# Hybrid block: layer norms, causal attention, expert mixture, state-space layer

A Trainium2 kernel in raw Bass, and a series of changes to it. Each change is traced through the code, then its result is given.

The kernel programs each engine's stream by hand and orders the engines with semaphores. In `attention`, `pe` projects each unit's queries and keys into two `misc` PSUM banks; `act` copies them out as the high parts `qs` and `ks`, and `dve` subtracts to get the low parts. For each head, `slots` runs twelve score chunks: `pe` multiplies, `act` takes the exponential into `probs`, `pool` zeroes the entries whose key comes after the query in the eight diagonal chunks, and `pe` multiplies by the values one slot later. Preparation of the next unit is spread over the same slots, and `fills` lists, for each use of a `misc` bank, the semaphore count at which the bank is free again.

## The inputs

The reference program's inputs, by name, type and shape:

~~~text
L0_attn_a_x: float32 [2, 1024, 128]
L0_attn_a_W_qk: float32 [128, 2048]
L0_attn_a_W_out: float32 [1024, 128]
L0_attn_b_W_in: float32 [128, 512]
L0_attn_b_b_in: float32 [512]
L0_attn_b_conv_w: float32 [256, 3]
L0_attn_b_conv_b: float32 [256]
L0_attn_b_W_dt: float32 [256, 64]
L0_attn_b_b_dt: float32 [64]
L0_attn_b_W_B: float32 [256, 64]
L0_attn_b_b_B: float32 [64]
L0_attn_b_W_C: float32 [256, 64]
L0_attn_b_b_C: float32 [64]
L0_attn_b_W_si: float32 [64, 256]
L0_attn_b_b_si: float32 [256]
L0_attn_b_D: float32 [256]
L0_attn_b_W_out: float32 [256, 128]
L0_attn_b_b_out: float32 [128]
L0_ffn_gate_w: float32 [128, 16]
L0_ffn_gate_b: float32 [16]
L0_ffn_shared_wg: float32 [128, 64]
L0_ffn_shared_wu: float32 [128, 64]
L0_ffn_shared_wd: float32 [64, 128]
L0_ffn_experts_wg: float32 [16, 128, 64]
L0_ffn_experts_wu: float32 [16, 128, 64]
L0_ffn_experts_wd: float32 [16, 64, 128]
~~~

## The kernel

This version passes the check below. Parts that the changes do not touch are left out, as marked.

~~~python
from contextlib import ExitStack
import concourse.bass as bass
from concourse import mybir
FP32 = mybir.dt.float32
F32R = mybir.dt.float32r
BF16 = mybir.dt.bfloat16
I32 = mybir.dt.int32
ALU = mybir.AluOpType
ACT = mybir.ActivationFunctionType
AX = mybir.AxisListType
P = 128
BATCH, SEQ, D = 2, 1024, 128
TOKENS = BATCH * SEQ
TILES = TOKENS // P
BANK = 512
GROUPS = TOKENS // BANK
PER = BANK // P
EPS = 1e-5
HEADS, DH = 16, 64
PAIRS = HEADS // 2
QT = SEQ // P
BETA = DH ** -0.5
MASKED = -3.0e38
EXPERTS, INTER = 16, 64
STEPS = EXPERTS // 2 + 1
INNER, STATE, TAPS = 256, 64, 3
def wait(eng, sem, value):
    if not isinstance(value, int) or value > 0:
        eng.wait_ge(sem, value)
def bcast(ap, n):
    return ap.unsqueeze(2).to_broadcast([ap.shape[0], ap.shape[1], n])
class Scope:
    def __init__(self, nc, tag):
        self.nc, self.tag, self.stack = nc, tag, ExitStack()
# ... lines 35 to 37 left out
    def __exit__(self, *a):
        return self.stack.__exit__(*a)
    def sb(self, name, shape, dt=FP32):
        return self.stack.enter_context(self.nc.sbuf_tensor(f"{self.tag}_{name}", shape, dt))
    def ps(self, name, n=1):
        banks = [self.stack.enter_context(self.nc.psum_tensor(f"{self.tag}_{name}{i}", [P, BANK], FP32))
                 for i in range(n)]
        return banks if n > 1 else banks[0]
    def sem(self, name):
        return self.stack.enter_context(self.nc.semaphore(f"{self.tag}_{name}"))
def layernorm_transposed(nc, tag, k, residual=None, load=None):
    with Scope(nc, tag) as s:
        tp = s.ps("tp", GROUPS)
# ... lines 51 to 61 left out
        def grp(t, n):
            return t[:, n * PER:(n + 1) * PER, :]
        def cols(t, n):
            return t[:, n * PER:(n + 1) * PER]
        with nc.Block() as block:
            if load:
                @block.sync
                def _(sp):
                    load(sp, x_loaded)
            @block.vector
            def _(dve):
                for n in range(GROUPS):
                    if load:
                        dve.wait_ge(x_loaded[n], 16)
                    dve.reduce_sum(cols(tot, n), grp(k.x, n), AX.X).then_inc(summed, 1)
                dve.wait_ge(summed, GROUPS)
                dve.tensor_scalar(mean[:, :], tot[:, :], 1.0 / D, None, ALU.mult).then_inc(meaned, 1)
                dve.wait_ge(meaned, 1)
                for n in range(GROUPS):
                    dve.tensor_tensor(grp(k.xn, n), grp(k.x, n), bcast(cols(mean, n), D),
                                      ALU.subtract).then_inc(centred, 1)
                for n in range(GROUPS):
                    dve.wait_ge(squared, n + 1)
                    dve.reduce_sum(cols(tot, n), grp(sq, n), AX.X).then_inc(summed, 1)
                dve.wait_ge(summed, 2 * GROUPS)
                dve.tensor_scalar(var[:, :], tot[:, :], 1.0 / D, EPS, ALU.mult, ALU.add).then_inc(varied, 1)
                dve.wait_ge(rooted, 1)
                dve.reciprocal(rstd[:, :], sd[:, :]).then_inc(inverted, 1)
                dve.wait_ge(inverted, 1)
                for n in range(GROUPS):
                    dve.tensor_tensor(grp(k.xn, n), grp(k.xn, n), bcast(cols(rstd, n), D),
                                      ALU.mult).then_inc(normed, 1)
                for n in range(GROUPS):
                    dve.wait_ge(high, n + 1)
                    c = slice(n * BANK, (n + 1) * BANK)
                    dve.tensor_tensor(k.xlo[:, c], tp[n][:, :], k.xhi[:, c].bitcast(FP32),
                                      ALU.subtract).then_inc(low, 1)
                if residual is not None:
                    dve.wait_ge(normed, GROUPS)
                    dve.tensor_tensor(residual[:, :, :], k.x[:, :, :], k.xn[:, :, :], ALU.add)
            @block.scalar
            def _(act):
                for n in range(GROUPS):
                    act.wait_ge(centred, n + 1)
                    act.activation(grp(sq, n), grp(k.xn, n), ACT.Square).then_inc(squared, 1)
                act.wait_ge(varied, 1)
                act.activation(sd[:, :], var[:, :], ACT.Sqrt).then_inc(rooted, 1)
                for n in range(GROUPS):
                    act.wait_ge(transposed, n + 1)
                    act.activation(k.xhi[:, n * BANK:(n + 1) * BANK], tp[n][:, :], ACT.Copy).then_inc(high, 1)
            @block.tensor
            def _(pe):
                for n in range(GROUPS):
                    pe.wait_ge(normed, n + 1)
                    for j in range(PER):
                        last = pe.transpose(tp[n][:, j * P:(j + 1) * P], k.xn[:, n * PER + j, :], k.ident[:, :])
                    last.then_inc(transposed, 1)
HALF = QT // 2
SCORE_CHUNKS = [(j, j, HALF) for j in range(HALF)] + [(j, max(j, HALF), QT) for j in range(QT)]
NCHUNK = len(SCORE_CHUNKS)
CHUNK_AT = [P * sum(b - a for _, a, b in SCORE_CHUNKS[:c]) for c in range(NCHUNK + 1)]
DIAGONAL = [c for c, (j, a, _) in enumerate(SCORE_CHUNKS) if a == j]
FIRST_HALF_STEPS = HALF
MAX_CHUNKS = [(i, 0, i + 1) for i in range(HALF)]
for _i in range(HALF, QT):
    MAX_CHUNKS += [(_i, 0, HALF), (_i, HALF, _i + 1)]
NMAX = len(MAX_CHUNKS)
MAX_PER_STEP = [1, 1, 1, 1, 1, 2, 2, 2, 1, 0, 0, 0]
MAX_FIRST = [sum(MAX_PER_STEP[:c]) for c in range(NCHUNK)]
PROJ_STEPS = [0, 2, 4, 6]
KNAT_STEPS = [2, 5]
MROW_STEP = 9
PROLOGUE_FILLS = 7
BODY_FILLS = [5, 3, 5, 3]
def attention(nc, k, w_qk):
    with Scope(nc, "at") as s:
        def four(name):
            return [[s.sb(f"{name}{u}{l}", [P, SEQ], F32R) for l in range(2)] for u in range(2)]
# ... lines 140 to 142 left out
        k_t = s.sb("k_t", [P, SEQ])
        w_raw = s.sb("w_raw", [P, 2, P])
        w_hi = s.sb("w_hi", [P, 2, P], F32R)
        w_lo = s.sb("w_lo", [P, 2, P], F32R)
        inv = s.sb("inv", [P, 2, BANK])
        row_max = s.sb("row_max", [P, 2, QT])
        half_max = s.sb("half_max", [P, 2, QT - HALF, 2])
        neg_block = s.sb("neg_block", [QT, QT, P])
        maskb = s.sb("maskb", [P, P], BF16)
        identb = s.sb("identb", [P, P], BF16)
        max_ps, sc_ps, out_ps, misc = s.ps("max", 2), s.ps("sc", 2), s.ps("out", 2), s.ps("misc", 2)
        consts, rows_set, pool_turns = s.sem("consts"), s.sem("rows_set"), s.sem("pool_turns")
        w_loaded, w_split = s.sem("w_loaded"), s.sem("w_split")
        proj_ready, knat_ps_ready = s.sem("proj_ready"), s.sem("knat_ps_ready")
        hi_done, lo_done, dup_done = s.sem("hi_done"), s.sem("lo_done"), s.sem("dup_done")
        kt_done, knat_done = s.sem("kt_done"), s.sem("knat_done")
        max_ready, max_taken = s.sem("max_ready"), s.sem("max_taken")
        row_max_done, row_max_t, mrow_done = s.sem("row_max_done"), s.sem("row_max_t"), s.sem("mrow_done")
        scores_ready, exp_done, masked = s.sem("scores_ready"), s.sem("exp_done"), s.sem("masked")
        av_done, ln_done = s.sem("av_done"), s.sem("ln_done")
        inv_done, out_used = s.sem("inv_done"), s.sem("out_used")
        wq_view = w_qk.rearrange("d (a c) -> d a c", a=2)
        def rows(l):
            return slice(DH * l, DH * l + DH)
        def fill_no(slot, i):
            return i if slot < 0 else PROLOGUE_FILLS + sum(BODY_FILLS[:slot]) + i
        def bank_of(slot, i):
            return fill_no(slot, i) % 2
        def fills(p):
            def unit_proj(slot, unit):
                return [(slot, i, lo_done, 8 * unit + 2 * i + 2) for i in range(4)]
            def unit_knat(slot, first, unit):
                return [(slot, first + i, knat_done, 2 * unit + i + 1) for i in range(2)]
            if p is None:
                return unit_proj(-1, 0) + unit_knat(-1, 4, 0) + [(-1, 6, mrow_done, 1)]
            found = unit_proj(0, 2 * p + 1) + [(0, 4, mrow_done, 4 * p + 2)]
            found += unit_knat(1, 0, 2 * p + 1) + [(1, 2, mrow_done, 4 * p + 3)]
            more = not is_last(p)
            found += (unit_proj(2, 2 * p + 2) if more else []) + [(2, 4, mrow_done, 4 * p + 4)]
            return found + (unit_knat(3, 0, 2 * p + 2) + [(3, 2, mrow_done, 4 * p + 5)] if more else [])
        def wait_fill_free(eng, p, slot, i):
            first = isinstance(p, int) and p == 0
            before = [] if slot < 0 else fills(None) if first else fills(p - 1)
            own = fills(None) if slot < 0 else fills(p)
            own = own[:[f[:2] for f in own].index((slot, i))]
            bank = bank_of(slot, i)
            for s_, i_, sem, value in reversed(before + own):
                if bank_of(s_, i_) == bank:
                    eng.wait_ge(sem, value)
                    break
            return bank
        def slots(emit, eng):
            for kk in range(4):
                emit(0, kk)
            with eng.Fori(1, PAIRS - 1) as p:
                for kk in range(4):
                    emit(p, kk)
            for kk in range(4):
                emit(PAIRS - 1, kk)
        def is_last(p, kk=3):
            return isinstance(p, int) and p == PAIRS - 1 and kk >= 3
        def next_unit(p, kk):
            return 2 * p + (1 if kk < 2 else 2)
        def no_prep(p, kk):
            return isinstance(p, int) and p == PAIRS - 1 and kk >= 2
        with nc.Block() as block:
            @block.sync
            def _(sp):
                def load_w(p):
                    wait(sp, w_split, 2 * p)
                    sp.dma_start(w_raw[:, :, :], wq_view[:, :, bass.ds(p * P, P)]).then_inc(w_loaded, 16)
                def duplicate(u, unit):
                    sp.wait_ge(hi_done, unit * 8 + 4)
                    for l in range(2):
                        sp.dma_start(q2[u][l][rows(l), :].bitcast(FP32),
                                     qs[u][l][rows(l), :].bitcast(FP32)).then_inc(dup_done, 16)
                    sp.wait_ge(hi_done, unit * 8 + 8)
                    for l in range(2):
                        sp.dma_start(ks[u][l][rows(1 - l), :].bitcast(FP32),
                                     ks[u][l][rows(l), :].bitcast(FP32)).then_inc(dup_done, 16)
                load_w(0)
                duplicate(0, 0)
                def body(p):
                    duplicate(1, 2 * p + 1)
                    if not is_last(p):
                        load_w(p + 1)
                        duplicate(0, 2 * p + 2)
                body(0)
                with sp.Fori(1, PAIRS - 1) as p:
                    body(p)
                body(PAIRS - 1)
                sp.wait_ge(dup_done, 64 * 2 * PAIRS)
            @block.gpsimd
            def _(pool):
                pool.memset(maskb[:, :], 0.0).then_inc(consts, 1)
                pool.memset(identb[:, :], 0.0).then_inc(consts, 1)
                pool.memset(neg_block[:, :, :], 0.0).then_inc(consts, 1)
                for u in range(2):
                    pool.memset(k_nat[u][:, :, 1, :], 1.0).then_inc(consts, 1)
                pool.wait_ge(consts, 5)
                pool.affine_select(out=maskb[:, :], in_=maskb[:, :], compare_op=ALU.is_ge, fill=MASKED,
                                   base=0, pattern=[[-1, P]], channel_multiplier=1).then_inc(consts, 1)
                pool.affine_select(out=identb[:, :], in_=identb[:, :], compare_op=ALU.not_equal, fill=1.0,
                                   base=0, pattern=[[-1, P]], channel_multiplier=1).then_inc(consts, 1)
                pool.affine_select(out=neg_block[:, :, :], in_=neg_block[:, :, :], compare_op=ALU.not_equal,
                                   fill=-1.0, base=0, pattern=[[-1, QT], [0, P]],
                                   channel_multiplier=1).then_inc(consts, 1)
                def split_w(p):
                    pool.wait_ge(w_loaded, 16 * (p + 1))
                    wait(pool, proj_ready, 8 * p)
                    pool.sem_inc(pool_turns, 1)
                    pool.tensor_copy(w_hi[:, :, :], w_raw[:, :, :]).then_inc(w_split, 1)
                    pool.wait_ge(w_split, 2 * p + 1)
                    pool.sem_inc(pool_turns, 1)
                    pool.tensor_tensor(w_lo[:, :, :], w_raw[:, :, :], w_hi[:, :, :].bitcast(FP32),
                                       ALU.subtract).then_inc(w_split, 1)
                split_w(0)
                def slot(p, kk):
                    h = 4 * p + kk
                    if kk == 1 and not is_last(p):
                        split_w(p + 1)
                    for c in DIAGONAL:
                        pool.wait_ge(exp_done, NCHUNK * h + c + 1)
                        pool.sem_inc(pool_turns, 1)
                        v = probs[:, CHUNK_AT[c]:CHUNK_AT[c] + P]
                        pool.affine_select(out=v, in_=v, compare_op=ALU.is_ge, fill=0.0, base=0,
                                           pattern=[[1, P]], channel_multiplier=-1).then_inc(masked, 1)
                slots(slot, pool)
            @block.scalar
            def _(act):
                def proj_half(p, slot_no, u, unit, i):
                    bank = bank_of(slot_no, i)
                    act.wait_ge(proj_ready, 4 * unit + i + 1)
                    c = slice((i % 2) * BANK, (i % 2 + 1) * BANK)
                    if i >= 2:
                        act.activation(k_t[:, c], misc[bank][:, :], ACT.Copy).then_inc(kt_done, 1)
                    dst = qs if i < 2 else ks
                    for l in range(2):
                        act.activation(dst[u][l][rows(l), c], misc[bank][rows(l), :], ACT.Copy)\
                           .then_inc(hi_done, 1)
                def knat_half(p, slot_no, u, unit, i):
                    bank = bank_of(slot_no, i)
                    act.wait_ge(knat_ps_ready, 2 * unit + (i % 4) + 1)
                    act.activation(k_nat[u][:, HALF * (i % 4):HALF * (i % 4 + 1), 0::2, :],
                                   misc[bank][:, :].rearrange("p (t l d) -> p t l d", t=HALF, l=2),
                                   ACT.Copy).then_inc(knat_done, 1)
                def invert(g, l, half):
                    act.wait_ge(av_done, NCHUNK * g + (NCHUNK if half else FIRST_HALF_STEPS))
                    act.activation(inv[rows(l), half, :], out_ps[half][rows(1 - l), :], ACT.Ln).then_inc(ln_done, 1)
                    act.wait_ge(ln_done, 2 * g + half + 1)
                    act.activation(inv[rows(l), half, :], inv[rows(l), half, :], ACT.Exp, scale=-1.0)\
                       .then_inc(inv_done, 1)
                act.preload_act_table_set("natural_log_exp_and_others")
                for i in range(4):
                    proj_half(0, -1, 0, 0, i)
                for i in range(2):
                    bank = bank_of(-1, 4 + i)
                    act.wait_ge(knat_ps_ready, i + 1)
                    act.activation(k_nat[0][:, HALF * i:HALF * (i + 1), 0::2, :],
                                   misc[bank][:, :].rearrange("p (t l d) -> p t l d", t=HALF, l=2),
                                   ACT.Copy).then_inc(knat_done, 1)
                def slot(p, kk):
                    h = 4 * p + kk
                    zero = isinstance(p, int) and p == 0
                    for c in range(NCHUNK):
                        act.wait_ge(scores_ready, NCHUNK * h + c + 1)
                        if not (zero and kk == 0):
                            act.wait_ge(av_done, NCHUNK * (h - 1) + c + 1)
                        a, b = CHUNK_AT[c], CHUNK_AT[c + 1]
                        bank = (NCHUNK * kk + c) % 2
                        act.activation(probs[:, a:b], sc_ps[bank][:, 0:b - a], ACT.Exp, scale=BETA)\
                           .then_inc(exp_done, 1)
                        if c == 0 and not (zero and kk < 2):
                            invert(h - 2, kk % 2, 1)
                        if c == FIRST_HALF_STEPS and not (zero and kk == 0):
                            invert(h - 1, (kk + 1) % 2, 0)
                        if not no_prep(p, kk):
                            unit, u = next_unit(p, kk), (kk // 2 + 1) % 2
                            if kk % 2 == 0 and c - 1 in PROJ_STEPS:
                                proj_half(p, kk, u, unit, PROJ_STEPS.index(c - 1))
                            if kk % 2 == 1 and c - 1 in KNAT_STEPS:
                                knat_half(p, kk, u, unit, KNAT_STEPS.index(c - 1))
                slots(slot, act)
                invert(4 * PAIRS - 2, 0, 1)
                invert(4 * PAIRS - 1, 1, 0)
                invert(4 * PAIRS - 1, 1, 1)
            @block.vector
            def _(dve):
                for u in range(2):
                    for l in range(2):
                        o = DH * (1 - l)
                        dve.memset(q2[u][l][o:o + DH, :].bitcast(FP32), 0.0).then_inc(rows_set, 1)
                        dve.memset(k2[u][l][o:o + DH, :].bitcast(FP32), 0.0).then_inc(rows_set, 1)
                dve.wait_ge(rows_set, 8)
                for u in range(2):
                    for l in range(2):
                        o = DH * (1 - l)
                        dve.memset(k2[u][l][o:o + QT, :].bitcast(FP32), 1.0).then_inc(rows_set, 1)
                def low_half(p, slot_no, u, unit, i):
                    bank = bank_of(slot_no, i)
                    c = slice((i % 2) * BANK, (i % 2 + 1) * BANK)
                    for l in range(2):
                        dve.wait_ge(hi_done, 8 * unit + 2 * i + l + 1)
                        if i < 2:
                            dst, hi = qs[u][l][rows(1 - l), c], qs[u][l][rows(l), c]
                        else:
                            dst, hi = k2[u][l][rows(l), c], ks[u][l][rows(l), c]
                        dve.tensor_tensor(dst, misc[bank][rows(l), :], hi.bitcast(FP32), ALU.subtract)\
                           .then_inc(lo_done, 1)
                def maxima(h, kk, c):
                    i, a, b = MAX_CHUNKS[c]
                    dst = row_max[:, kk % 2, i:i + 1] if i < HALF else half_max[:, kk % 2, i - HALF, (a > 0):(a > 0) + 1]
                    dve.wait_ge(max_ready, NMAX * h + c + 1)
                    dve.reduce_max(dst, max_ps[(NMAX * kk + c) % 2][:, 0:(b - a) * P], AX.X).then_inc(max_taken, 1)
                def join_maxima(h, kk):
                    dve.wait_ge(max_taken, NMAX * (h + 1))
                    dve.reduce_max(row_max[:, kk % 2, HALF:QT], half_max[:, kk % 2, :, :], AX.X)\
                       .then_inc(row_max_done, 1)
                def max_row(h, p, slot_no, i, u, l):
                    bank = bank_of(slot_no, i)
                    dve.wait_ge(row_max_t, h + 1)
                    o = DH * (1 - l)
                    mt = misc[bank][0:QT, 0:P].unsqueeze(1).to_broadcast([QT, QT, P])
                    dve.tensor_tensor(q2[u][l][o:o + QT, :].rearrange("r (i q) -> r i q", i=QT), mt,
                                      neg_block[:, :, :], ALU.mult)\
                       .then_inc(mrow_done, 1)
                def scale_out(g, p, kk, half):
                    l = kk % 2
                    dve.wait_ge(inv_done, 2 * g + half + 1)
                    at = p * (BATCH * SEQ) + (kk // 2) * SEQ + half * BANK
                    dve.tensor_tensor(k.attn_t[rows(l), bass.ds(at, BANK)], out_ps[half][rows(l), :],
                                      inv[rows(l), half, :], ALU.mult).then_inc(out_used, 1)
                for i in range(4):
                    low_half(0, -1, 0, 0, i)
                for c in range(NMAX):
                    maxima(0, 0, c)
                join_maxima(0, 0)
                dve.wait_ge(consts, 8)
                dve.wait_ge(rows_set, 12)
                max_row(0, 0, -1, 6, 0, 0)
                def slot(p, kk):
                    h = 4 * p + kk
                    zero = isinstance(p, int) and p == 0
                    nk = (kk + 1) % 4
                    for c in range(NCHUNK):
                        if not is_last(p, kk):
                            for m in range(MAX_FIRST[c], MAX_FIRST[c] + MAX_PER_STEP[c]):
                                maxima(h + 1, nk, m)
                        if c == 2 and not (zero and kk < 2):
                            scale_out(h - 2, p if kk >= 2 else p - 1, (kk + 2) % 4, 1)
                        if c == FIRST_HALF_STEPS + 1 and not (zero and kk == 0):
                            scale_out(h - 1, p if kk >= 1 else p - 1, (kk + 3) % 4, 0)
                        if kk % 2 == 0 and not no_prep(p, kk) and c - 2 in PROJ_STEPS:
                            low_half(p, kk, (kk // 2 + 1) % 2, next_unit(p, kk), PROJ_STEPS.index(c - 2))
                        if c == MROW_STEP - 1 and not is_last(p, kk):
                            join_maxima(h + 1, nk)
                    if not is_last(p, kk):
                        max_row(h + 1, p, kk, BODY_FILLS[kk] - 1, nk // 2, nk % 2)
                slots(slot, dve)
                last = PAIRS - 1
                scale_out(4 * PAIRS - 2, last, 2, 1)
                scale_out(4 * PAIRS - 1, last, 3, 0)
                scale_out(4 * PAIRS - 1, last, 3, 1)
            @block.tensor
            def _(pe):
                def project(p, slot_no, b, unit, i):
                    bank = wait_fill_free(pe, p, slot_no, i)
                    a = i // 2
                    c = slice(b * SEQ + (i % 2) * BANK, b * SEQ + (i % 2 + 1) * BANK)
                    pe.matmul(misc[bank][:, :], w_hi[:, a, :], k.xhi[:, c], start=True, stop=False)
                    pe.matmul(misc[bank][:, :], w_hi[:, a, :], k.xlo[:, c], start=False, stop=False)
                    pe.matmul(misc[bank][:, :], w_lo[:, a, :], k.xhi[:, c], start=False, stop=True)\
                      .then_inc(proj_ready, 1)
                def turn_k(p, slot_no, first, unit, i):
                    bank = wait_fill_free(pe, p, slot_no, first + i)
                    pe.wait_ge(kt_done, 2 * unit + i + 1)
                    for t in range(HALF):
                        j = HALF * i + t
                        last = pe.transpose(misc[bank][:, t * P:(t + 1) * P], k_t[:, j * P:(j + 1) * P],
                                            k.ident[:, :])
                    last.then_inc(knat_ps_ready, 1)
                def max_scores(h, kk, c):
                    i, a, b = MAX_CHUNKS[c]
                    u, l = kk // 2, kk % 2
                    n = (NMAX * kk + c) % 2
                    wait(pe, max_taken, NMAX * h + c - 1)
                    diag = b == i + 1
                    pe_last = pe.matmul(max_ps[n][:, 0:(b - a) * P], qs[u][l][:, i * P:(i + 1) * P],
                                        ks[u][l][:, a * P:b * P], start=True, stop=not diag)
                    if diag:
                        o = (i - a) * P
                        pe_last = pe.matmul(max_ps[n][:, o:o + P], identb[:, :], maskb[:, :], start=False, stop=True)
                    pe_last.then_inc(max_ready, 1)
                def wait_unit(unit):
                    pe.wait_ge(hi_done, 8 * (unit + 1))
                    pe.wait_ge(lo_done, 8 * (unit + 1))
                    pe.wait_ge(dup_done, 64 * (unit + 1))
                def turn_max(h, kk, p, slot_no, i):
                    bank = wait_fill_free(pe, p, slot_no, i)
                    pe.wait_ge(row_max_done, h + 1)
                    pe.transpose(misc[bank][0:QT, 0:P], row_max[:, kk % 2, :], k.ident[:, :])\
                      .then_inc(row_max_t, 1)
                def scores(h, kk, c):
                    j, a, b = SCORE_CHUNKS[c]
                    u, l = kk // 2, kk % 2
                    n = (NCHUNK * kk + c) % 2
                    if c == 0:
                        pe.wait_ge(mrow_done, h + 1)
                    wait(pe, exp_done, NCHUNK * h + c - 1)
                    o = sc_ps[n][:, 0:(b - a) * P]
                    pe.matmul(o, ks[u][l][:, j * P:(j + 1) * P], qs[u][l][:, a * P:b * P], start=True, stop=False)
                    pe.matmul(o, k2[u][l][:, j * P:(j + 1) * P], q2[u][l][:, a * P:b * P], start=False, stop=True)\
                      .then_inc(scores_ready, 1)
                def outputs(g, kk, c):
                    j, a, b = SCORE_CHUNKS[c]
                    u, l = kk // 2, kk % 2
                    half = int(c >= FIRST_HALF_STEPS)
                    if c == 0:
                        pe.wait_ge(masked, len(DIAGONAL) * (g + 1) - 2)
                    if c >= NCHUNK - 2:
                        pe.wait_ge(masked, len(DIAGONAL) * g + DIAGONAL.index(c) + 1)
                    if c in (0, FIRST_HALF_STEPS):
                        wait(pe, out_used, 2 * g + half - 1)
                    o = (a - half * HALF) * P
                    kn = k_nat[u][:, j, l:l + 2, :].rearrange("p l d -> p (l d)")
                    pe.matmul(out_ps[half][:, o:o + (b - a) * P], kn, probs[:, CHUNK_AT[c]:CHUNK_AT[c + 1]],
                              start=(j == 0), stop=(c in (FIRST_HALF_STEPS - 1, NCHUNK - 1)))\
                      .then_inc(av_done, 1)
                pe.wait_ge(w_split, 2)
                for i in range(4):
                    project(0, -1, 0, 0, i)
# ... lines 474 to 480 left out
                turn_max(0, 0, 0, -1, 6)
                def slot(p, kk):
                    h = 4 * p + kk
                    zero = isinstance(p, int) and p == 0
                    nk = (kk + 1) % 4
                    for c in range(NCHUNK):
                        if not (zero and kk == 0):
                            if c == 0 and kk % 2 == 1:
                                pe.wait_ge(knat_done, 2 * (2 * p + kk // 2 + 1))
                            outputs(h - 1, (kk + 3) % 4, c)
                        scores(h, kk, c)
                        if not is_last(p, kk):
                            if c == 0 and kk % 2 == 1:
                                wait_unit(next_unit(p, kk))
                            for m in range(MAX_FIRST[c], MAX_FIRST[c] + MAX_PER_STEP[c]):
                                max_scores(h + 1, nk, m)
                        if not no_prep(p, kk):
                            unit = next_unit(p, kk)
                            if kk % 2 == 0 and c in PROJ_STEPS:
                                if kk == 2 and c == PROJ_STEPS[0]:
                                    pe.wait_ge(w_split, 2 * (p + 2))
                                project(p, kk, (kk // 2 + 1) % 2, unit, PROJ_STEPS.index(c))
                            if kk % 2 == 1 and c in KNAT_STEPS:
                                turn_k(p, kk, 0, unit, KNAT_STEPS.index(c))
                        if c == MROW_STEP and not is_last(p, kk):
                            turn_max(h + 1, nk, p, kk, BODY_FILLS[kk] - 1)
# ... lines 507 to 509 left out
RING = 2
BUFS = 3
LAST = STEPS - 1
NSTEPS = STEPS * GROUPS
PREPARE = dict(centre=-21, square=-19, variance=-18, root=-16, norm=-16, residual=-15, turn=-14, high=-13,
               low=-13, logits=-10, sigmoid=-9, natural=-7, route1=-7, route2=-6, route3=-5, turn_w=-3,
               w_high=-2, w_low=-3)
FINISH = dict(add_up=1, centre=2, square=4, variance=5, root=6, norm=6, turn=7, high=8, low=8)
SOURCE_TILES = [[-23, -22.8, -22.6, -22.4], [-20, -19, -18, -17], [-13, -10, -9, -6.5], [-6.4, -6.3, -6.2, -2.5]]
SOURCE_ADDED = [-22, -12.5, -4.5, -1.3]
ORDER = ["source", "add_up"] + list(PREPARE)
# ... lines 521 to 532 left out
class GroupNorm:
# ... lines 534 to 540 left out
    def centre(self, dve, n, x):
        dve.reduce_sum(self.tot[:, :], x, AX.X).then_inc(self.small, 1)
        dve.wait_ge(self.small, 4 * n + 1)
        dve.tensor_scalar(self.mean[:, :], self.tot[:, :], 1.0 / D, None, ALU.mult).then_inc(self.small, 1)
        dve.wait_ge(self.small, 4 * n + 2)
        dve.tensor_tensor(self.xc[:, :, :], x, bcast(self.mean[:, :], D), ALU.subtract).then_inc(self.centred, 1)
    def variance(self, dve, n):
        dve.wait_ge(self.squared, n + 1)
# ... lines 549 to 551 left out
    def norm(self, dve, n):
        dve.wait_ge(self.rooted, n + 1)
        dve.reciprocal(self.rstd[:, :], self.sd[:, :]).then_inc(self.small, 1)
        dve.wait_ge(self.small, 4 * n + 4)
        wait(dve, self.turned, n)
        dve.tensor_tensor(self.xn[:, :, :], self.xc[:, :, :], bcast(self.rstd[:, :], D), ALU.mult)\
           .then_inc(self.normed, 1)
    def low_part(self, dve, n, lo, hi, bank):
        dve.wait_ge(self.high, n + 1)
        dve.tensor_tensor(lo, bank[:, :], hi.bitcast(FP32), ALU.subtract).then_inc(self.low, 1)
    def square(self, act, n):
        act.wait_ge(self.centred, n + 1)
        act.activation(self.sq[:, :, :], self.xc[:, :, :], ACT.Square).then_inc(self.squared, 1)
    def root(self, act, n):
        act.wait_ge(self.varied, n + 1)
        act.activation(self.sd[:, :], self.var[:, :], ACT.Sqrt).then_inc(self.rooted, 1)
    def high_part(self, act, n, hi, bank):
        act.wait_ge(self.turned, n + 1)
        act.activation(hi, bank[:, :], ACT.Copy).then_inc(self.high, 1)
    def turn(self, pe, n, bank, ident):
        pe.wait_ge(self.normed, n + 1)
        for t in range(PER):
            last = pe.transpose(bank[:, t * P:(t + 1) * P], self.xn[:, t, :], ident[:, :])
        last.then_inc(self.turned, 1)
def mixture(nc, tag, k, f, source, source_ready=None, weights=None, next_norm=False, store=None, prefetch=None):
    with Scope(nc, tag) as s:
        g_ps, u_ps, wb_ps, acc, misc = s.ps("g", RING), s.ps("u", RING), s.ps("wb"), s.ps("acc"), s.ps("misc", 2)
# ... lines 579 to 623 left out
        with nc.Block() as block:
            @block.tensor
            def _(pe):
                def up(out, hi, lo, st, n):
                    wh = hi[:, 2 * st:2 * st + 2, :].rearrange("p e i -> p (e i)")
                    wl = lo[:, 2 * st:2 * st + 2, :].rearrange("p e i -> p (e i)")
# ... lines 630 to 632 left out
                def down(g):
                    n, st = divmod(g, STEPS)
                    pe.wait_ge(hid_ready, g + 1)
                    if st == 0:
                        wait(pe, acc_used, n)
                    for t in range(PER):
                        last = pe.matmul(acc[:, t * P:(t + 1) * P], hid[g % BUFS][:, t * P:(t + 1) * P],
# ... lines 640 to 642 left out
                def spread(g):
                    n, st = divmod(g, STEPS)
                    if st == 0:
                        pe.wait_ge(wt_low, n + 1)
                    wait(pe, wb_copied, LAST * n + st)
                    pe.matmul(wb_ps[:, :], f.sel[:, st, :], f.wt[:, cols(n)],
                              start=True, stop=True).then_inc(wb_ready, 1)
                def step(g):
# ... lines 651 to 661 left out
                    if st == 0:
                        pe.wait_ge(before.low, n + 1)
                    wait(pe, gated, g - RING + 1)
                    up(g_ps[r], f.wg_hi, f.wg_lo, st, n).then_inc(g_ready, 1)
                    if g == 0:
                        spread(0)
                        spread(1)
                    elif ahead(g + 1):
                        spread(g + 1)
                    wait(pe, hid_ready, g - RING + 1)
                    up(u_ps[r], f.wu_hi, f.wu_lo, st, n).then_inc(u_ready, 1)
                    if g > 1:
                        down(g - 2)
                def emit(piece, n, kind):
# ... lines 676 to 681 left out
                    elif piece == "turn" and kind == "prepare":
                        wait(pe, nat_read, n)
                        before.turn(pe, n, misc[0], k.ident)
                    elif piece == "turn":
                        if n == 0:
                            pe.wait_ge(before.low, GROUPS)
                        else:
                            pe.wait_ge(nat_read, GROUPS)
                            pe.wait_ge(after.low, n)
                        after.turn(pe, n, misc[0], k.ident)
                    elif piece == "logits":
                        if n == 0 and weights:
                            pe.wait_ge(low_split, 1)
                        pe.wait_ge(before.low, n + 1)
                        wait(pe, wt_low, n)
                        o = misc[1][0:EXPERTS, :]
                        pe.matmul(o, f.gate_hi[:, :], k.xhi[:, cols(n)], start=True, stop=False)
# ... lines 699 to 701 left out
                    elif piece == "natural":
                        pe.wait_ge(scored, n + 1)
                        if next_norm:
                            wait(pe, after.low, n - 2)
                        for t in range(PER):
                            last = pe.transpose(misc[0][:, t * EXPERTS:(t + 1) * EXPERTS],
# ... lines 708 to 716 left out
            def _(act):
                def copy_weights(g):
                    n, st = divmod(g, STEPS)
                    act.wait_ge(wb_ready, LAST * n + st + 1)
                    wait(act, weighted, LAST * n + st - 1)
                    act.activation(wb[(LAST * n + st) % 2][:, :], wb_ps[:, :], ACT.Copy).then_inc(wb_copied, 1)
                def step(g):
# ... lines 724 to 727 left out
                    act.wait_ge(g_ready, g + 1)
                    wait(act, hid_ready, g - BUFS + 1)
                    act.activation(gate[g % BUFS][:, :], g_ps[g % RING][:, :], ACT.Silu).then_inc(gated, 1)
                    if ahead(g + 1):
                        copy_weights(g + 1)
                def emit(piece, n, kind):
# ... lines 734 to 746 left out
                    elif piece == "sigmoid":
                        act.wait_ge(logit_ready, n + 1)
                        wait(act, nat_ready, n)
                        act.activation(score_t[:, :], misc[1][0:EXPERTS, :], ACT.Sigmoid, bias=f.gate_b[:, :])\
                           .then_inc(scored, 1)
# ... lines 752 to 762 left out
            def _(dve):
# ... lines 764 to 775 left out
                def step(g):
# ... lines 777 to 784 left out
                    dve.wait_ge(u_ready, g + 1)
                    wait(dve, down_done, g - BUFS + 1)
                    left = prod[r] if st < LAST else gate[r]
                    dve.tensor_tensor(hid[r][:, :], left[:, :], u_ps[g % RING][:, :], ALU.mult).then_inc(hid_ready, 1)
# ... lines 789 to 854 left out
            def _(pool):
                if weights:
                    pool.iota(iota_i[:, :, :], pattern=[[0, PER], [1, EXPERTS]], base=0, channel_multiplier=0)\
                        .then_inc(iota_made, 1)
                    pool.memset(sel[:, :, :], 0.0).then_inc(sel_made, 1)
                    for i, (half, top) in enumerate(((0, 0), (0, 32), (1, 0), (1, 32))):
                        pool.wait_ge(sel_made, i + 1)
                        v = sel[top:top + EXPERTS, :, half * INTER:(half + 1) * INTER]
                        pool.affine_select(out=v, in_=v, compare_op=ALU.not_equal, fill=1.0, base=-half,
                                           pattern=[[-2, EXPERTS // 2], [0, INTER]], channel_multiplier=1)\
                            .then_inc(sel_made, 1)
                    pool.wait_ge(sel_made, 5)
                def step(g):
                    if g is None or g == NSTEPS:
                        return
                    n, st = divmod(g, STEPS)
                    if st < LAST:
                        pool.wait_ge(gated, g + 1)
                        pool.wait_ge(wb_copied, LAST * n + st + 1)
                        wait(pool, hid_ready, g - BUFS + 1)
                        pool.tensor_tensor(prod[g % BUFS][:, :], gate[g % BUFS][:, :],
                                           wb[(LAST * n + st) % 2][:, :], ALU.mult)\
                            .then_inc(weighted, 1)
                def emit(piece, n, kind):
                    wait(pool, summed, n)
                    pool.wait_ge(before.normed, n + 1)
                    pool.tensor_tensor(grp(k.xr, n), grp(k.x, n), before.xn[:, :, :], ALU.add).then_inc(summed, 1)
                interleave(("residual",), emit, step)
            if weights or store is not None:
                @block.sync
                def _(sp):
                    if weights:
                        sp.dma_start(gate_raw[:, :], weights["gate_w"]).then_inc(loaded, 16)
                        sp.dma_start(f.gate_b[:, :], weights["gate_b"].rearrange("(e a) -> e a", a=1)).then_inc(loaded, 16)
                        for n in ("wg", "wu"):
                            sp.dma_start(raw[n][:, 0:EXPERTS, :], weights[f"experts_{n}"].rearrange("e d i -> d e i"))\
                              .then_inc(loaded, 16)
                            sp.dma_start(raw[n][:, EXPERTS, :], weights[f"shared_{n}"]).then_inc(loaded, 16)
                        sp.dma_start(f.wd[:, 0:EXPERTS // 2, :],
                                     weights["experts_wd"].rearrange("(p e) i d -> (e i) p d", e=2)).then_inc(loaded, 16)
                        sp.dma_start(f.wd[0:INTER, EXPERTS // 2, :], weights["shared_wd"]).then_inc(loaded, 16)
                        if prefetch:
                            prefetch(sp)
                        sp.wait_ge(loaded, 16 * 8)
                    if store is not None:
                        for n in range(GROUPS):
                            sp.wait_ge(acc_used, n + 1)
                            sp.dma_start(grp(store, n), grp(k.x, n)).then_inc(stored, 16)
                        sp.wait_ge(stored, 16 * GROUPS)
class StateSpaceWeights:
    def __init__(self, s, ins):
        KT = INNER // P
# ... lines 907 to 938 left out
def state_space(nc, k, v, z):
    KT = INNER // P
    PAD = TAPS - 1
    with Scope(nc, "ss") as s:
# ... lines 943 to 967 left out
        N_IN = 2 * KT * GROUPS
        with nc.Block() as block:
            @block.gpsimd
            def _(pool):
                for c in range(KT):
                    pool.memset(xm[c][:, :, 0:PAD], 0.0).then_inc(padded, 1)
# ... lines 974 to 1115 left out
    def pick(prefix):
        return {n[len(prefix):]: a for n, a in ins.items() if n.startswith(prefix)}
# ... lines 1118 to 1122 left out
                def _(sp):
                    sp.dma_start(out_view, t[:, :, :]).then_inc(done, 16)
                    sp.wait_ge(done, 16)
# ... lines 1126 to 1134 left out
            def _(pool):
                pool.memset(k.ident[:, :], 0.0).then_inc(ident_made, 1)
                pool.wait_ge(ident_made, 1)
                pool.affine_select(out=k.ident[:, :], in_=k.ident[:, :], compare_op=ALU.not_equal, fill=1.0,
                                   base=0, pattern=[[-1, P]], channel_multiplier=1)
# ... lines 1140 to 1151 left out
def rest(nc, k, r, ins, pick, out_view, dump, stop_after):
    KT = INNER // P
# ... lines 1154 to 1176 left out
            def _(sp):
                sp.dma_start(w_out[:, :, :], ins["attn_a_W_out"].rearrange("(p r) n -> r p n", r=P)).then_inc(w_loaded, 16)
# ... lines 1179 to 1191 left out
def kernel(**inputs):
# ... lines 1193 to 1197 left out
    for name, a in inputs.items():
        a = np.ascontiguousarray(a)
        arrays[f"in_{name}"] = a
        ins[name[len("L0_"):]] = nc.dram_tensor(f"in_{name}", a.shape, mybir.dt.from_np(a.dtype),
                                                kind="ExternalInput").ap()
    out = nc.dram_tensor("out", (BATCH, SEQ, D), FP32, kind="ExternalOutput").ap()
# ... lines 1204 to 1207 left out
~~~

## The check

Each version is built for the chip and then run in the instruction-level simulator with its race detector on. The run must end, and the outputs must be finite and agree with the reference within bounds. A version can fail by a data race (a PSUM bank conflict among them), a semaphore race, a deadlock, NaN or inf, wrong values, a read of memory that it has not written, or a refusal by the build. The simulator fills memory that was never written with NaN and refuses most reads of bytes that still belong to an earlier tile.

## Change 1, to the kernel above

~~~diff
--- before.py
+++ after.py
@@ -155,7 +155,7 @@
         w_loaded, w_split = s.sem("w_loaded"), s.sem("w_split")
         proj_ready, knat_ps_ready = s.sem("proj_ready"), s.sem("knat_ps_ready")
         hi_done, lo_done, dup_done = s.sem("hi_done"), s.sem("lo_done"), s.sem("dup_done")
-        kt_done, knat_done = s.sem("kt_done"), s.sem("knat_done")
+        kt_done, knat_done, k_low = s.sem("kt_done"), s.sem("knat_done"), s.sem("k_low")
         max_ready, max_taken = s.sem("max_ready"), s.sem("max_taken")
         row_max_done, row_max_t, mrow_done = s.sem("row_max_done"), s.sem("row_max_t"), s.sem("mrow_done")
         scores_ready, exp_done, masked = s.sem("scores_ready"), s.sem("exp_done"), s.sem("masked")
@@ -170,7 +170,8 @@
             return fill_no(slot, i) % 2
         def fills(p):
             def unit_proj(slot, unit):
-                return [(slot, i, lo_done, 8 * unit + 2 * i + 2) for i in range(4)]
+                return [(slot, i, lo_done, 4 * unit + 2 * i + 2) for i in range(2)] + \
+                    [(slot, i, hi_done, 8 * unit + 2 * i + 2) for i in (2, 3)]
             def unit_knat(slot, first, unit):
                 return [(slot, first + i, knat_done, 2 * unit + i + 1) for i in range(2)]
             if p is None:
@@ -256,12 +257,25 @@
                     pool.sem_inc(pool_turns, 1)
                     pool.tensor_tensor(w_lo[:, :, :], w_raw[:, :, :], w_hi[:, :, :].bitcast(FP32),
                                        ALU.subtract).then_inc(w_split, 1)
+                def k_low_half(u, unit, i):
+                    c = slice((i % 2) * BANK, (i % 2 + 1) * BANK)
+                    pool.wait_ge(hi_done, 8 * unit + 2 * i + 2)
+                    pool.sem_inc(pool_turns, 1)
+                    pool.wait_ge(kt_done, 2 * unit + i - 1)
+                    pool.sem_inc(pool_turns, 1)
+                    for l in range(2):
+                        pool.tensor_tensor(k2[u][l][rows(l), c], k_t[rows(l), c], ks[u][l][rows(l), c].bitcast(FP32),
+                                           ALU.subtract).then_inc(k_low, 1)
                 split_w(0)
+                k_low_half(0, 0, 2)
+                k_low_half(0, 0, 3)
                 def slot(p, kk):
                     h = 4 * p + kk
                     if kk == 1 and not is_last(p):
                         split_w(p + 1)
                     for c in DIAGONAL:
+                        if kk % 2 == 0 and not no_prep(p, kk) and c in (HALF + 4, HALF + 5):
+                            k_low_half((kk // 2 + 1) % 2, next_unit(p, kk), c - HALF - 2)
                         pool.wait_ge(exp_done, NCHUNK * h + c + 1)
                         pool.sem_inc(pool_turns, 1)
                         v = probs[:, CHUNK_AT[c]:CHUNK_AT[c] + P]
@@ -275,6 +289,8 @@
                     act.wait_ge(proj_ready, 4 * unit + i + 1)
                     c = slice((i % 2) * BANK, (i % 2 + 1) * BANK)
                     if i >= 2:
+                        if i == 2:
+                            wait(act, k_low, 4 * unit)
                         act.activation(k_t[:, c], misc[bank][:, :], ACT.Copy).then_inc(kt_done, 1)
                     dst = qs if i < 2 else ks
                     for l in range(2):
@@ -340,15 +356,11 @@
                         dve.memset(k2[u][l][o:o + QT, :].bitcast(FP32), 1.0).then_inc(rows_set, 1)
                 def low_half(p, slot_no, u, unit, i):
                     bank = bank_of(slot_no, i)
-                    c = slice((i % 2) * BANK, (i % 2 + 1) * BANK)
+                    c = slice(i * BANK, (i + 1) * BANK)
                     for l in range(2):
                         dve.wait_ge(hi_done, 8 * unit + 2 * i + l + 1)
-                        if i < 2:
-                            dst, hi = qs[u][l][rows(1 - l), c], qs[u][l][rows(l), c]
-                        else:
-                            dst, hi = k2[u][l][rows(l), c], ks[u][l][rows(l), c]
-                        dve.tensor_tensor(dst, misc[bank][rows(l), :], hi.bitcast(FP32), ALU.subtract)\
-                           .then_inc(lo_done, 1)
+                        dve.tensor_tensor(qs[u][l][rows(1 - l), c], misc[bank][rows(l), :],
+                                          qs[u][l][rows(l), c].bitcast(FP32), ALU.subtract).then_inc(lo_done, 1)
                 def maxima(h, kk, c):
                     i, a, b = MAX_CHUNKS[c]
                     dst = row_max[:, kk % 2, i:i + 1] if i < HALF else half_max[:, kk % 2, i - HALF, (a > 0):(a > 0) + 1]
@@ -372,7 +384,7 @@
                     at = p * (BATCH * SEQ) + (kk // 2) * SEQ + half * BANK
                     dve.tensor_tensor(k.attn_t[rows(l), bass.ds(at, BANK)], out_ps[half][rows(l), :],
                                       inv[rows(l), half, :], ALU.mult).then_inc(out_used, 1)
-                for i in range(4):
+                for i in range(2):
                     low_half(0, -1, 0, 0, i)
                 for c in range(NMAX):
                     maxima(0, 0, c)
@@ -392,7 +404,7 @@
                             scale_out(h - 2, p if kk >= 2 else p - 1, (kk + 2) % 4, 1)
                         if c == FIRST_HALF_STEPS + 1 and not (zero and kk == 0):
                             scale_out(h - 1, p if kk >= 1 else p - 1, (kk + 3) % 4, 0)
-                        if kk % 2 == 0 and not no_prep(p, kk) and c - 2 in PROJ_STEPS:
+                        if kk % 2 == 0 and not no_prep(p, kk) and c - 2 in PROJ_STEPS[:2]:
                             low_half(p, kk, (kk // 2 + 1) % 2, next_unit(p, kk), PROJ_STEPS.index(c - 2))
                         if c == MROW_STEP - 1 and not is_last(p, kk):
                             join_maxima(h + 1, nk)
@@ -435,7 +447,7 @@
                     pe_last.then_inc(max_ready, 1)
                 def wait_unit(unit):
                     pe.wait_ge(hi_done, 8 * (unit + 1))
-                    pe.wait_ge(lo_done, 8 * (unit + 1))
+                    pe.wait_ge(lo_done, 4 * (unit + 1))
                     pe.wait_ge(dup_done, 64 * (unit + 1))
                 def turn_max(h, kk, p, slot_no, i):
                     bank = wait_fill_free(pe, p, slot_no, i)
@@ -448,6 +460,8 @@
                     n = (NCHUNK * kk + c) % 2
                     if c == 0:
                         pe.wait_ge(mrow_done, h + 1)
+                        if kk % 2 == 0:
+                            pe.wait_ge(k_low, 2 * (h + 2))
                     wait(pe, exp_done, NCHUNK * h + c - 1)
                     o = sc_ps[n][:, 0:(b - a) * P]
                     pe.matmul(o, ks[u][l][:, j * P:(j + 1) * P], qs[u][l][:, a * P:b * P], start=True, stop=False)
~~~

The low parts of the keys move from `dve`, reading `misc`, to `pool`, reading `k_t`, with a new semaphore `k_low` and halved `lo_done` counts. Two things are to be checked: whether successive `pool` instructions on different partition halves finish in an order that every awaited count relies on, and whether `k_t` and `ks` keep their contents until `k_low_half` has read them.

`k_low_half` issues two subtractions, on `rows(0)` (partitions 0 to 63) and on `rows(1)` (64 to 127). A Q7 core's sixteen-partition share is counted from the operand's first partition, so both use the same four cores and `k_low` rises in program order. An `affine_select` on `probs` covers 128 partitions: there 64 to 79 are core 4's share, while in the `l == 1` subtraction they are core 0's. The Trainium skill's GPSIMD page says that a core starts the next instruction once its own share is done.

`DIAGONAL` is 0 to 3 and 8 to 11. In slot 0, ahead of chunk 8, `k_low_half(1, 1, 2)` waits only for `hi_done` 14 and `kt_done` 3. Neither follows `masked`, whose waits stand in `outputs`, skipped in that slot. Core 0 can read `k_t` on 64 to 79 while core 4 still reads `probs` there: a race. The select of chunk 8 has the mirrored fault, later in program order.

`k_t` and `ks` are refilled behind `wait(act, k_low, 4 * unit)`, so that place holds.

Verdict: it fails with a data race.

Result: the version failed with a data race.

~~~text
RaceCondition: Serialization hazard (Pool instruction with Q7 core 4 reading SBUF partitions 64-79 then Pool instruction with Q7 core 0 reading SBUF partitions 64-79): the earlier instruction is Pool instruction #26 and engine Pool is only synchronized with Pool instructions through #22 when the current instruction issues; two Q7 cores both reading, or both writing, the same 16 SBUF partitions at the same time can corrupt data and hang the Pool engine (seen on trn2 hardware). Make the Pool engine wait for the earlier instruction's completion before it issues the current one.
Earlier instruction:
[cut]
~~~

## Change 2, to the kernel above

~~~diff
--- before.py
+++ after.py
@@ -155,7 +155,7 @@
         w_loaded, w_split = s.sem("w_loaded"), s.sem("w_split")
         proj_ready, knat_ps_ready = s.sem("proj_ready"), s.sem("knat_ps_ready")
         hi_done, lo_done, dup_done = s.sem("hi_done"), s.sem("lo_done"), s.sem("dup_done")
-        kt_done, knat_done = s.sem("kt_done"), s.sem("knat_done")
+        kt_done, knat_done, k_low = s.sem("kt_done"), s.sem("knat_done"), s.sem("k_low")
         max_ready, max_taken = s.sem("max_ready"), s.sem("max_taken")
         row_max_done, row_max_t, mrow_done = s.sem("row_max_done"), s.sem("row_max_t"), s.sem("mrow_done")
         scores_ready, exp_done, masked = s.sem("scores_ready"), s.sem("exp_done"), s.sem("masked")
@@ -170,7 +170,8 @@
             return fill_no(slot, i) % 2
         def fills(p):
             def unit_proj(slot, unit):
-                return [(slot, i, lo_done, 8 * unit + 2 * i + 2) for i in range(4)]
+                return [(slot, i, lo_done, 4 * unit + 2 * i + 2) for i in range(2)] + \
+                    [(slot, i, hi_done, 8 * unit + 2 * i + 2) for i in (2, 3)]
             def unit_knat(slot, first, unit):
                 return [(slot, first + i, knat_done, 2 * unit + i + 1) for i in range(2)]
             if p is None:
@@ -256,17 +257,42 @@
                     pool.sem_inc(pool_turns, 1)
                     pool.tensor_tensor(w_lo[:, :, :], w_raw[:, :, :], w_hi[:, :, :].bitcast(FP32),
                                        ALU.subtract).then_inc(w_split, 1)
+                def k_low_half(u, unit, i, before=None):
+                    c = slice((i % 2) * BANK, (i % 2 + 1) * BANK)
+                    pool.wait_ge(hi_done, 8 * unit + 2 * i + 2)
+                    pool.sem_inc(pool_turns, 1)
+                    pool.wait_ge(kt_done, 2 * unit + i - 1)
+                    pool.sem_inc(pool_turns, 1)
+                    for l in range(2):
+                        if l == 1 or before is not None:
+                            pool.wait_ge(*((k_low, 4 * unit + 2 * (i - 2) + 1) if l else before))
+                            pool.sem_inc(pool_turns, 1)
+                        pool.tensor_tensor(k2[u][l][rows(l), c], k_t[rows(l), c], ks[u][l][rows(l), c].bitcast(FP32),
+                                           ALU.subtract).then_inc(k_low, 1)
                 split_w(0)
+                k_low_half(0, 0, 2, (w_split, 2))
+                k_low_half(0, 0, 3, (k_low, 2))
+                pool.wait_ge(k_low, 4)
                 def slot(p, kk):
                     h = 4 * p + kk
                     if kk == 1 and not is_last(p):
                         split_w(p + 1)
+                    prepare = kk % 2 == 0 and not no_prep(p, kk)
+                    def between(i, before):
+                        unit = next_unit(p, kk)
+                        k_low_half((kk // 2 + 1) % 2, unit, i, before)
+                        pool.wait_ge(k_low, 4 * unit + 2 * (i - 1))
+                        pool.sem_inc(pool_turns, 1)
                     for c in DIAGONAL:
+                        if prepare and c == NCHUNK - QT // 2:
+                            between(2, (masked, len(DIAGONAL) * h + DIAGONAL.index(c)))
                         pool.wait_ge(exp_done, NCHUNK * h + c + 1)
                         pool.sem_inc(pool_turns, 1)
                         v = probs[:, CHUNK_AT[c]:CHUNK_AT[c] + P]
                         pool.affine_select(out=v, in_=v, compare_op=ALU.is_ge, fill=0.0, base=0,
                                            pattern=[[1, P]], channel_multiplier=-1).then_inc(masked, 1)
+                    if prepare:
+                        between(3, (masked, len(DIAGONAL) * (h + 1)))
                 slots(slot, pool)
             @block.scalar
             def _(act):
@@ -275,6 +301,8 @@
                     act.wait_ge(proj_ready, 4 * unit + i + 1)
                     c = slice((i % 2) * BANK, (i % 2 + 1) * BANK)
                     if i >= 2:
+                        if i == 2:
+                            wait(act, k_low, 4 * unit)
                         act.activation(k_t[:, c], misc[bank][:, :], ACT.Copy).then_inc(kt_done, 1)
                     dst = qs if i < 2 else ks
                     for l in range(2):
@@ -388,11 +416,11 @@
                         if not is_last(p, kk):
                             for m in range(MAX_FIRST[c], MAX_FIRST[c] + MAX_PER_STEP[c]):
                                 maxima(h + 1, nk, m)
-                        if c == 2 and not (zero and kk < 2):
+                        if c == 1 and not (zero and kk < 2):
                             scale_out(h - 2, p if kk >= 2 else p - 1, (kk + 2) % 4, 1)
                         if c == FIRST_HALF_STEPS + 1 and not (zero and kk == 0):
                             scale_out(h - 1, p if kk >= 1 else p - 1, (kk + 3) % 4, 0)
-                        if kk % 2 == 0 and not no_prep(p, kk) and c - 2 in PROJ_STEPS:
+                        if kk % 2 == 0 and not no_prep(p, kk) and c - 2 in PROJ_STEPS[:2]:
                             low_half(p, kk, (kk // 2 + 1) % 2, next_unit(p, kk), PROJ_STEPS.index(c - 2))
                         if c == MROW_STEP - 1 and not is_last(p, kk):
                             join_maxima(h + 1, nk)
@@ -435,7 +463,7 @@
                     pe_last.then_inc(max_ready, 1)
                 def wait_unit(unit):
                     pe.wait_ge(hi_done, 8 * (unit + 1))
-                    pe.wait_ge(lo_done, 8 * (unit + 1))
+                    pe.wait_ge(lo_done, 4 * (unit + 1))
                     pe.wait_ge(dup_done, 64 * (unit + 1))
                 def turn_max(h, kk, p, slot_no, i):
                     bank = wait_fill_free(pe, p, slot_no, i)
@@ -448,6 +476,8 @@
                     n = (NCHUNK * kk + c) % 2
                     if c == 0:
                         pe.wait_ge(mrow_done, h + 1)
+                        if kk % 2 == 0:
+                            pe.wait_ge(k_low, 2 * (h + 2))
                     wait(pe, exp_done, NCHUNK * h + c - 1)
                     o = sc_ps[n][:, 0:(b - a) * P]
                     pe.matmul(o, ks[u][l][:, j * P:(j + 1) * P], qs[u][l][:, a * P:b * P], start=True, stop=False)
~~~

The low parts of the keys are computed on `pool` from `k_t` under `k_low`, the second half after a slot's masking, and one `scale_out` moves to step 1. Two things are to be checked: whether the `between` waits on `masked` and `k_low` are reachable and order `pool`'s writes, and whether `low_half` raises `lo_done` for every unit exactly as `fills` and `wait_unit` count it.

`between(2, ...)` stands ahead of chunk 8, where `DIAGONAL.index(c)` is 4; four selects of the slot precede it, so `masked` reaches 8h + 4. `between(3, ...)` waits for 8h + 8 after all eight. `k_low` enters at 4 * unit, and the waits for +1, +2, +3 and +4 each name subtractions already issued. The first place holds.

The slots call `low_half` for `PROJ_STEPS[:2]`, but the prologue keeps `for i in range(4):`, and `low_half` keeps its key branch, so `dve` still reads `misc[0]` at `i == 2`. `fills(None)` now frees that fill on `hi_done` 6, which `act` alone raises. Fill 4 has the same bank: `turn_k` transposes into `misc[0]` after `hi_done` 6 and `kt_done` 1. The `l == 0` subtraction, let go at `hi_done` 5, is ordered before neither, so `pe` writes a bank that `dve` is reading.

The prologue also lifts `lo_done` to 8 where 4 is counted, but that count misleads only from slot 0 on. `dve` and `pool` both write `k2[0]`, and nothing orders those writes either, a second fault.

Verdict: it fails with a data race.

Result: the version failed with a data race.

~~~text
PsumBankConflict: PSUM bank conflict (core 0): PE WRITE(at_misc0) and the earlier DVE READ(at_misc0) both use PSUM bank 6, partitions 0-31, and nothing orders them: the earlier instruction is DVE instruction #40 and engine PE is only synchronized with DVE instructions through #39. Two engines may not access one 2048-byte PSUM bank within the same 32-partition quadrant at the same time, reads included and whether or not their bytes overlap (here partitions 0-63 on DVE and 0-127 on PE): the bank is one single-ported RAM per partition and the hardware does not arbitrate. On trn2 the NEFF runs to completion and NRT reports TRAINIUM_NC_ERROR_TYPE_PSUM_COLLISION (NRT_EXEC_COMPLETED_WITH_ERR, code 1004), a colliding read can return corrupted data and a colliding Activation or DVE write is mostly dropped; measured for every pairing of a PE write, an Activation read or write and a DVE read or write in one block, clean across quadrants and across banks. Order the two with a semaphore wait, or put them on different banks. (neuron-cc's scheduler fences such pairs, in a pass concourse does not run; Tile serializes the accesses to each PSUM bank.)
[cut]
~~~

## Change 3, to the kernel above

This one passes the check and is taken as given; a later change starts from it.

~~~diff
--- before.py
+++ after.py
@@ -155,7 +155,7 @@
         w_loaded, w_split = s.sem("w_loaded"), s.sem("w_split")
         proj_ready, knat_ps_ready = s.sem("proj_ready"), s.sem("knat_ps_ready")
         hi_done, lo_done, dup_done = s.sem("hi_done"), s.sem("lo_done"), s.sem("dup_done")
-        kt_done, knat_done = s.sem("kt_done"), s.sem("knat_done")
+        kt_done, knat_done, k_low = s.sem("kt_done"), s.sem("knat_done"), s.sem("k_low")
         max_ready, max_taken = s.sem("max_ready"), s.sem("max_taken")
         row_max_done, row_max_t, mrow_done = s.sem("row_max_done"), s.sem("row_max_t"), s.sem("mrow_done")
         scores_ready, exp_done, masked = s.sem("scores_ready"), s.sem("exp_done"), s.sem("masked")
@@ -170,7 +170,8 @@
             return fill_no(slot, i) % 2
         def fills(p):
             def unit_proj(slot, unit):
-                return [(slot, i, lo_done, 8 * unit + 2 * i + 2) for i in range(4)]
+                return [(slot, i, lo_done, 4 * unit + 2 * i + 2) for i in range(2)] + \
+                    [(slot, i, hi_done, 8 * unit + 2 * i + 2) for i in (2, 3)]
             def unit_knat(slot, first, unit):
                 return [(slot, first + i, knat_done, 2 * unit + i + 1) for i in range(2)]
             if p is None:
@@ -256,12 +257,33 @@
                     pool.sem_inc(pool_turns, 1)
                     pool.tensor_tensor(w_lo[:, :, :], w_raw[:, :, :], w_hi[:, :, :].bitcast(FP32),
                                        ALU.subtract).then_inc(w_split, 1)
+                def k_low_half(u, unit, i, before=None):
+                    c = slice((i % 2) * BANK, (i % 2 + 1) * BANK)
+                    pool.wait_ge(hi_done, 8 * unit + 2 * i + 2)
+                    pool.sem_inc(pool_turns, 1)
+                    pool.wait_ge(kt_done, 2 * unit + i - 1)
+                    pool.sem_inc(pool_turns, 1)
+                    for l in range(2):
+                        if l == 1 or before is not None:
+                            pool.wait_ge(*((k_low, 4 * unit + 2 * (i - 2) + 1) if l else before))
+                            pool.sem_inc(pool_turns, 1)
+                        pool.tensor_tensor(k2[u][l][rows(l), c], k_t[rows(l), c], ks[u][l][rows(l), c].bitcast(FP32),
+                                           ALU.subtract).then_inc(k_low, 1)
                 split_w(0)
+                k_low_half(0, 0, 2, (w_split, 2))
+                k_low_half(0, 0, 3, (k_low, 2))
+                pool.wait_ge(k_low, 4)
                 def slot(p, kk):
                     h = 4 * p + kk
                     if kk == 1 and not is_last(p):
                         split_w(p + 1)
                     for c in DIAGONAL:
+                        if kk % 2 == 0 and not no_prep(p, kk) and c in (HALF + 4, HALF + 5):
+                            i = c - HALF - 2
+                            k_low_half((kk // 2 + 1) % 2, next_unit(p, kk), i,
+                                       (masked, len(DIAGONAL) * h + DIAGONAL.index(c)))
+                            pool.wait_ge(k_low, 4 * next_unit(p, kk) + 2 * (i - 1))
+                            pool.sem_inc(pool_turns, 1)
                         pool.wait_ge(exp_done, NCHUNK * h + c + 1)
                         pool.sem_inc(pool_turns, 1)
                         v = probs[:, CHUNK_AT[c]:CHUNK_AT[c] + P]
@@ -275,6 +297,8 @@
                     act.wait_ge(proj_ready, 4 * unit + i + 1)
                     c = slice((i % 2) * BANK, (i % 2 + 1) * BANK)
                     if i >= 2:
+                        if i == 2:
+                            wait(act, k_low, 4 * unit)
                         act.activation(k_t[:, c], misc[bank][:, :], ACT.Copy).then_inc(kt_done, 1)
                     dst = qs if i < 2 else ks
                     for l in range(2):
@@ -372,7 +396,7 @@
                     at = p * (BATCH * SEQ) + (kk // 2) * SEQ + half * BANK
                     dve.tensor_tensor(k.attn_t[rows(l), bass.ds(at, BANK)], out_ps[half][rows(l), :],
                                       inv[rows(l), half, :], ALU.mult).then_inc(out_used, 1)
-                for i in range(4):
+                for i in range(2):
                     low_half(0, -1, 0, 0, i)
                 for c in range(NMAX):
                     maxima(0, 0, c)
@@ -392,7 +416,7 @@
                             scale_out(h - 2, p if kk >= 2 else p - 1, (kk + 2) % 4, 1)
                         if c == FIRST_HALF_STEPS + 1 and not (zero and kk == 0):
                             scale_out(h - 1, p if kk >= 1 else p - 1, (kk + 3) % 4, 0)
-                        if kk % 2 == 0 and not no_prep(p, kk) and c - 2 in PROJ_STEPS:
+                        if kk % 2 == 0 and not no_prep(p, kk) and c - 2 in PROJ_STEPS[:2]:
                             low_half(p, kk, (kk // 2 + 1) % 2, next_unit(p, kk), PROJ_STEPS.index(c - 2))
                         if c == MROW_STEP - 1 and not is_last(p, kk):
                             join_maxima(h + 1, nk)
@@ -435,7 +459,7 @@
                     pe_last.then_inc(max_ready, 1)
                 def wait_unit(unit):
                     pe.wait_ge(hi_done, 8 * (unit + 1))
-                    pe.wait_ge(lo_done, 8 * (unit + 1))
+                    pe.wait_ge(lo_done, 4 * (unit + 1))
                     pe.wait_ge(dup_done, 64 * (unit + 1))
                 def turn_max(h, kk, p, slot_no, i):
                     bank = wait_fill_free(pe, p, slot_no, i)
@@ -448,6 +472,8 @@
                     n = (NCHUNK * kk + c) % 2
                     if c == 0:
                         pe.wait_ge(mrow_done, h + 1)
+                        if kk % 2 == 0:
+                            pe.wait_ge(k_low, 2 * (h + 2))
                     wait(pe, exp_done, NCHUNK * h + c - 1)
                     o = sc_ps[n][:, 0:(b - a) * P]
                     pe.matmul(o, ks[u][l][:, j * P:(j + 1) * P], qs[u][l][:, a * P:b * P], start=True, stop=False)
~~~

## Change 4, on top of change 3

~~~diff
--- before.py
+++ after.py
@@ -297,8 +297,6 @@
                     act.wait_ge(proj_ready, 4 * unit + i + 1)
                     c = slice((i % 2) * BANK, (i % 2 + 1) * BANK)
                     if i >= 2:
-                        if i == 2:
-                            wait(act, k_low, 4 * unit)
                         act.activation(k_t[:, c], misc[bank][:, :], ACT.Copy).then_inc(kt_done, 1)
                     dst = qs if i < 2 else ks
                     for l in range(2):
@@ -364,15 +362,11 @@
                         dve.memset(k2[u][l][o:o + QT, :].bitcast(FP32), 1.0).then_inc(rows_set, 1)
                 def low_half(p, slot_no, u, unit, i):
                     bank = bank_of(slot_no, i)
-                    c = slice((i % 2) * BANK, (i % 2 + 1) * BANK)
+                    c = slice(i * BANK, (i + 1) * BANK)
                     for l in range(2):
                         dve.wait_ge(hi_done, 8 * unit + 2 * i + l + 1)
-                        if i < 2:
-                            dst, hi = qs[u][l][rows(1 - l), c], qs[u][l][rows(l), c]
-                        else:
-                            dst, hi = k2[u][l][rows(l), c], ks[u][l][rows(l), c]
-                        dve.tensor_tensor(dst, misc[bank][rows(l), :], hi.bitcast(FP32), ALU.subtract)\
-                           .then_inc(lo_done, 1)
+                        dve.tensor_tensor(qs[u][l][rows(1 - l), c], misc[bank][rows(l), :],
+                                          qs[u][l][rows(l), c].bitcast(FP32), ALU.subtract).then_inc(lo_done, 1)
                 def maxima(h, kk, c):
                     i, a, b = MAX_CHUNKS[c]
                     dst = row_max[:, kk % 2, i:i + 1] if i < HALF else half_max[:, kk % 2, i - HALF, (a > 0):(a > 0) + 1]
~~~

The wait on `k_low` before `act` refills `k_t` is removed, and `low_half` is reduced to its query branch with a simpler column slice. Two things are to be checked: whether every `low_half` call passes an `i` for which the new slice names the same columns, and whether the remaining semaphores order the refill of `k_t` and `ks` after `k_low_half` has read the previous unit.

`low_half` is called from `for i in range(2):` and from the slots under `c - 2 in PROJ_STEPS[:2]`, that is steps 0 and 2, whose `PROJ_STEPS.index` is 0 and 1. For these the new slice gives columns 0 to 511 and 512 to 1023, the same as `i % 2` gave, inside the 1024 columns of `qs`. The dropped key branch had no caller left.

`k_t` has one buffer. In a slot of even `kk`, `act` refills it for unit n at chunks 5 and 7, after `act.wait_ge(scores_ready, NCHUNK * h + c + 1)`. `pe` raises that slot's `scores_ready` only behind `pe.wait_ge(k_low, 2 * (h + 2))`. With `kk` 0, n is 2p + 1 and the count is 8p + 4; with `kk` 2, n is 2p + 2 and the count is 8p + 8. Both equal 4n, and `pool` raises four per unit, so every subtraction of units below n has finished reading `k_t`. The removed wait asked for the same 4n, and for unit 0 it waited for nothing. `ks[u]` held unit n - 2, which that count covers too.

Verdict: it passes the check.

Result: the version passed the check.

## Change 5, on top of change 4

~~~diff
--- before.py
+++ after.py
@@ -277,18 +277,22 @@
                     h = 4 * p + kk
                     if kk == 1 and not is_last(p):
                         split_w(p + 1)
+                    prepare = kk % 2 == 0 and not no_prep(p, kk)
+                    def between(i, before):
+                        unit = next_unit(p, kk)
+                        k_low_half((kk // 2 + 1) % 2, unit, i, before)
+                        pool.wait_ge(k_low, 4 * unit + 2 * (i - 1))
+                        pool.sem_inc(pool_turns, 1)
                     for c in DIAGONAL:
-                        if kk % 2 == 0 and not no_prep(p, kk) and c in (HALF + 4, HALF + 5):
-                            i = c - HALF - 2
-                            k_low_half((kk // 2 + 1) % 2, next_unit(p, kk), i,
-                                       (masked, len(DIAGONAL) * h + DIAGONAL.index(c)))
-                            pool.wait_ge(k_low, 4 * next_unit(p, kk) + 2 * (i - 1))
-                            pool.sem_inc(pool_turns, 1)
+                        if prepare and c == NCHUNK - QT // 2:
+                            between(2, (masked, len(DIAGONAL) * h + DIAGONAL.index(c)))
                         pool.wait_ge(exp_done, NCHUNK * h + c + 1)
                         pool.sem_inc(pool_turns, 1)
                         v = probs[:, CHUNK_AT[c]:CHUNK_AT[c] + P]
                         pool.affine_select(out=v, in_=v, compare_op=ALU.is_ge, fill=0.0, base=0,
                                            pattern=[[1, P]], channel_multiplier=-1).then_inc(masked, 1)
+                    if prepare:
+                        between(3, (masked, len(DIAGONAL) * (h + 1)))
                 slots(slot, pool)
             @block.scalar
             def _(act):
@@ -297,6 +301,8 @@
                     act.wait_ge(proj_ready, 4 * unit + i + 1)
                     c = slice((i % 2) * BANK, (i % 2 + 1) * BANK)
                     if i >= 2:
+                        if i == 2:
+                            wait(act, k_low, 4 * unit)
                         act.activation(k_t[:, c], misc[bank][:, :], ACT.Copy).then_inc(kt_done, 1)
                     dst = qs if i < 2 else ks
                     for l in range(2):
~~~

The second `k_low_half` of a slot moves behind the slot's last `affine_select`, both calls go through a helper `between`, and `act` again waits on `k_low` before refilling `k_t`. Two things are to be checked: whether the waits on `masked` and `k_low` can all be met without a cycle among `pool`, `act` and `pe`, and whether `k2` is complete before `scores` reads it.

`between(2, ...)` runs ahead of chunk 8 and awaits `masked` 8h + 4; `between(3, ...)` runs behind chunk 11 and awaits 8h + 8. Both count selects that `pool` has already issued, and the waits for `k_low` 4 * unit + 2 and + 4 name the helper's own pairs. `hi_done` and `kt_done` come from `act` at chunks 5 and 7 of the slot. To get there `act` needs `scores_ready` and `av_done`; `outputs(h - 1, ...)` asks for `masked` up to 8h, all from the previous slot. `scores` asks for `k_low` 2 * (h + 2), which equals 4 * unit for the unit being prepared, and the returned wait in `act` asks for the same. `pool` raised that count two slots earlier or in the prologue, so no circle closes.

The keys' rows of `k2` take four subtractions per unit. That unit's scores start two slots later, where `2 * (h + 2)` is 4 * (unit + 1): both column halves and both row halves are done. `k_t` is next written in that later slot, at chunk 5, behind the same count.

Verdict: it passes the check.

Result: the version passed the check.
